# A change to a kernel

A Trainium2 kernel in Tile for eight cores. Each change is traced through the code before it is run; then its result is given, and at the end why.

## The inputs

From the reference program:

~~~python
kernel_name = 'mk_decoder_postln_d1_seqx_r4_33bc7c'
~~~

The reference program's inputs, by name, type and shape, before any split over the cores:

~~~text
x: bfloat16 [16, 256, 256]
ctx_2048: bfloat16 [16, 77, 512]
L0_attn_Wqkv: bfloat16 [256, 768]
L0_attn_Wproj: bfloat16 [256, 256]
L0_attn_bproj: bfloat16 [256]
L0_xattn_w_qkv: bfloat16 [768, 256]
L0_xattn_w_proj: bfloat16 [256, 256]
L0_xattn_b_proj: bfloat16 [256]
L0_ffn_router_w: bfloat16 [8, 256]
L0_ffn_router_b: bfloat16 [8]
L0_ffn_gate_w: bfloat16 [8, 1024, 256]
L0_ffn_up_w: bfloat16 [8, 1024, 256]
L0_ffn_down_w: bfloat16 [8, 256, 1024]
~~~

## The kernel

This version passes the check below.

~~~python
import contextlib
import concourse.bass as bass
import concourse.tile as tile
from concourse import mybir
FP32 = mybir.dt.float32
BF16 = mybir.dt.bfloat16
U32 = mybir.dt.uint32
AF = mybir.ActivationFunctionType
ALU = mybir.AluOpType
AX = mybir.AxisListType
B = 2
N = 256
C = 256
H = 16
D = 16
NC = 77
T = 4
E = 8
F = 1024
CAP = 96
MAIN = 64
REM = 32
EPS = 1e-5
GROUPS = [list(range(8))]
def input_shard_spec():
    all8 = ("core_a", "core_b", "hbm")
    return {
        "x": (all8, None, None),
        "ctx_2048": (all8, None, None),
        "L0_ffn_gate_w": (all8, None, None),
        "L0_ffn_up_w": (all8, None, None),
        "L0_ffn_down_w": (all8, None, None),
    }
def bc(ap, pos, n):
    v = ap.unsqueeze(pos)
    shape = list(v.shape)
    shape[pos] = n
    return v.to_broadcast(shape)
def kernel(tc, ins, outs):
    nc = tc.nc
    ins = {k: v[tuple(slice(None) for _ in v.shape)] for k, v in ins.items()}
    x, ctx = ins["x"], ins["ctx_2048"]
    out = outs[0][:, :, :]
    wqkv, wproj, bproj = ins["L0_attn_Wqkv"], ins["L0_attn_Wproj"], ins["L0_attn_bproj"]
    wqkv2, wproj2, bproj2 = ins["L0_xattn_w_qkv"], ins["L0_xattn_w_proj"], ins["L0_xattn_b_proj"]
    rw, rb = ins["L0_ffn_router_w"], ins["L0_ffn_router_b"]
    gw, uw, dw = ins["L0_ffn_gate_w"], ins["L0_ffn_up_w"], ins["L0_ffn_down_w"]
    with tc.sbuf_pool(name="sb", bufs=1) as sb, tc.psum_pool(name="ps", bufs=1) as ps, \
         tc.manual_schedule(engines={mybir.EngineType.PE, mybir.EngineType.Activation}):
        def tl(name, shape, dt=BF16, tag=None, bufs=1):
            return sb.tile(shape, dt, name=name, tag=tag or name, bufs=bufs)
        def bank(tag, shape, dt=FP32):
            return ps.tile(shape, dt, name=tag, tag=tag, bufs={"sc": 2, "av": 2, "m": 2}[tag])
        queue = []
        now = [0]
        def later(n, fn):
            queue.append((now[0] + n, len(queue), fn))
        def tick():
            now[0] += 1
            while True:
                due = [q for q in queue if q[0] <= now[0]]
                if not due:
                    return
                q = min(due, key=lambda q: q[:2])
                queue.remove(q)
                q[2]()
        def flush():
            while queue:
                tick()
        x_sb = [tl(f"x_sb{b}", [128, 2, C]) for b in range(B)]
        w_qkv = tl("w_qkv", [128, 2, 768])
        nc.sync.dma_start(x_sb[0][:], x[0].rearrange("(u p) c -> p u c", p=128))
        nc.scalar.dma_start(w_qkv[:], wqkv.rearrange("(k p) c -> p k c", p=128))
        nc.sync.dma_start(x_sb[1][:], x[1].rearrange("(u p) c -> p u c", p=128))
        raw = tl("raw", [128, 6144])
        gw_n = raw[:, 0:2048].rearrange("p (k c) -> p k c", c=C)
        uw_n = raw[:, 2048:4096].rearrange("p (k c) -> p k c", c=C)
        dw_n = raw[:, 4096:6144].rearrange("p (k c) -> p k c", c=F)
        nc.sync.dma_start(gw_n, gw.rearrange("e (k p) c -> p (e k) c", p=128))
        nc.scalar.dma_start(uw_n, uw.rearrange("e (k p) c -> p (e k) c", p=128))
        nc.sync.dma_start(dw_n, dw.rearrange("e (k p) c -> p (e k) c", p=128))
        w_proj = tl("w_proj", [128, 2, C])
        nc.scalar.dma_start(w_proj[:], wproj.rearrange("(k p) c -> p k c", p=128))
        bp_bc = tl("bp_bc", [128, C])
        nc.sync.dma_start(bp_bc[:], bproj.partition_broadcast(128))
        w2_n = tl("w2_n", [128, 6, C])
        nc.sync.dma_start(w2_n[:], wqkv2.rearrange("(k p) c -> p k c", p=128))
        ctx_sb = tl("ctx_sb", [NC, B, 512])
        nc.sync.dma_start(ctx_sb[:], ctx.rearrange("b m c -> m b c"))
        wp2_n = tl("wp2_n", [128, 2, C])
        nc.sync.dma_start(wp2_n[:], wproj2.rearrange("(k p) c -> p k c", p=128))
        bp2_bc = tl("bp2_bc", [128, C])
        nc.sync.dma_start(bp2_bc[:], bproj2.partition_broadcast(128))
        rw_n = tl("rw_n", [E, C])
        nc.sync.dma_start(rw_n[:], rw)
        rb_bc = tl("rb_bc", [128, E])
        nc.sync.dma_start(rb_bc[:], rb.partition_broadcast(128))
        ones = tl("ones", [128, 128])
        nc.vector.memset(ones[:], 1.0)
        warm = bank("av", [128, 512])
        for _ in range(20):
            nc.tensor.matmul(warm[:, 0:128], ones[:], ones[:], start=True, stop=True)
        ident = tl("ident", [128, 128])
        nc.gpsimd.affine_select(out=ident[:], in_=ones[:], pattern=[[-1, 128]], compare_op=ALU.is_equal,
                                fill=0.0, base=0, channel_multiplier=1)
        pidx = tl("pidx", [128, 1], mybir.dt.int32)
        nc.gpsimd.iota(pidx[:], pattern=[[0, 1]], base=0, channel_multiplier=1)
        nc.vector.tensor_scalar(pidx[:], pidx[:], 4, 1, op0=ALU.logical_shift_right, op1=ALU.bitwise_and)
        par = tl("par", [128, 2], FP32)
        nc.vector.tensor_copy(par[:, 1:2], pidx[:])
        nc.vector.tensor_scalar(par[:, 0:1], par[:, 1:2], -1.0, 1.0, op0=ALU.mult, op1=ALU.add)
        neghalf = tl("neghalf", [128, 1], FP32)
        nc.gpsimd.memset(neghalf[:], -0.5)
        KS = [0, 56, 120, 176]
        band = tl("band", [80, 4, 64])
        nc.gpsimd.memset(band[:], 1.0)
        for j in range(4):
            off = KS[j] - 64 * j
            nc.gpsimd.affine_select(out=band[:, j, :], in_=band[:, j, :], pattern=[[1, 64]], compare_op=ALU.is_ge,
                                    fill=0.0, base=8 - off, channel_multiplier=-1)
            nc.gpsimd.affine_select(out=band[:, j, :], in_=band[:, j, :], pattern=[[-1, 64]], compare_op=ALU.is_ge,
                                    fill=0.0, base=8 + off, channel_multiplier=1)
        v1 = [tl(f"v1{b}", [80, 4, H, 17]) for b in range(B)]
        v2 = [tl(f"v2{b}", [128, 2, H, 17]) for b in range(B)]
        ve = tl("ve", [NC, B, H, 17])
        for t_ in (v1[0], v1[1], v2[0], v2[1], ve):
            nc.gpsimd.memset(t_[:].rearrange("p a h e -> p (a h) e")[:, :, 16:17], 1.0)
        upper = tl("upper", [128, 128])
        nc.gpsimd.affine_select(out=upper[:], in_=ones[:], pattern=[[1, 128]], compare_op=ALU.is_gt,
                                fill=0.0, base=0, channel_multiplier=-1)
        iota_e = tl("iota_e", [128, E], FP32)
        nc.gpsimd.iota(iota_e[:], pattern=[[1, E]], base=0, channel_multiplier=0, allow_small_or_imprecise_dtypes=True)
        iota_s = tl("iota_s", [128, CAP])
        nc.gpsimd.iota(iota_s[:], pattern=[[1, CAP]], base=1, channel_multiplier=0, allow_small_or_imprecise_dtypes=True)
        x1b = [tl(f"x1b{b}", [128, 2, C], FP32) for b in range(B)]
        x1h = [tl(f"x1h{b}", [128, 2, C]) for b in range(B)]
        x2h = [tl(f"x2h{b}", [128, 2, C]) for b in range(B)]
        x2l = [tl(f"x2l{b}", [128, 2, C]) for b in range(B)]
        w_every = tl("w_every", [128, E, 6144])
        w_mine = tl("w_mine", [128, 6144])
        w2T = tl("w2T", [128, 2, 768])
        wp2T = tl("wp2T", [128, 2, C])
        rwT = tl("rwT", [128, 2, E])
        keT = tl("keT", [128, 2, 2, B, NC])
        def ln_stats(src):
            st = tl("st", [128, 6], FP32, bufs=4)
            nc.vector.bn_stats(st[:], src)
            mv = tl("mv", [128, 2], FP32, bufs=4)
            nc.vector.bn_aggr(mv[:], st[:])
            rs = tl("rs", [128, 1], FP32, bufs=4)
            nc.vector.tensor_scalar_add(rs[:], mv[:, 1:2], EPS)
            nc.gpsimd.tensor_tensor(rs[:], rs[:], neghalf[:], op=ALU.pow)
            return mv[:, 0:1], rs[:]
        def normalise(eng, dst, src, mr):
            eng.tensor_scalar(dst, src, mr[0], mr[1], op0=ALU.subtract, op1=ALU.mult)
        def weights():
            for wi, wn in enumerate((gw_n, uw_n)):
                for k in range(2):
                    pt = bank("m", [128, 1024], BF16)
                    for f in range(8):
                        nc.tensor.transpose(pt[:, f * 128:(f + 1) * 128], wn[:, f, k * 128:(k + 1) * 128], ident[:])
                    dst = w_mine[:, wi * 2048 + k * 1024: wi * 2048 + (k + 1) * 1024]
                    nc.vector.tensor_copy(dst[:, 0:640], pt[:, 0:640])
                    nc.scalar.copy(dst[:, 640:1024], pt[:, 640:1024])
                    yield
            for g in range(2):
                pt = bank("m", [128, 1024], BF16)
                for f4 in range(4):
                    f = g * 4 + f4
                    for k in range(2):
                        nc.tensor.transpose(pt[:, f4 * 256 + k * 128: f4 * 256 + (k + 1) * 128],
                                            dw_n[:, k, f * 128:(f + 1) * 128], ident[:])
                dst = w_mine[:, 4096 + g * 1024: 4096 + (g + 1) * 1024]
                nc.vector.tensor_copy(dst[:, 0:640], pt[:, 0:640])
                nc.scalar.copy(dst[:, 640:1024], pt[:, 640:1024])
                yield
            with tc.collective(replica_groups=GROUPS, shared_outs=[w_every[:]], sems=1) as cc:
                (recv,) = cc.sems
                inc = cc.remote_dma_broadcast_einops(w_every[:], w_mine[:], remote_sem=recv, repeat="R p f -> S p R f")
                cc.wait_inc(recv, inc, acquire=[w_every[:]])
            yield
        def setup2():
            for b in range(B):
                nc.gpsimd.tensor_copy(ve[:, b, :, 0:16], ctx_sb[:, b, 256:512].rearrange("m (h d) -> m h d", d=16))
            for k in range(2):
                pt = bank("m", [128, 1024], BF16)
                for m in range(6):
                    nc.tensor.transpose(pt[:, m * 128:(m + 1) * 128], w2_n[:, m, k * 128:(k + 1) * 128], ident[:])
                nc.vector.tensor_copy(w2T[:, k, :], pt[:, 0:768])
                yield
            pt = bank("m", [128, 1024], BF16)
            for k in range(2):
                for m in range(2):
                    nc.tensor.transpose(pt[:, k * 256 + m * 128:k * 256 + (m + 1) * 128], wp2_n[:, m, k * 128:(k + 1) * 128], ident[:])
                nc.tensor.transpose(pt[:, 512 + k * 8:512 + k * 8 + 8], rw_n[:, k * 128:(k + 1) * 128], ident[0:E, 0:E])
            nc.vector.tensor_copy(wp2T[:].rearrange("p k c -> p (k c)"), pt[:, 0:512])
            nc.vector.tensor_copy(rwT[:].rearrange("p k c -> p (k c)"), pt[:, 512:528])
            yield
            pt = bank("m", [128, 1024], BF16)
            for a in range(2):
                for b in range(B):
                    o = (a * 2 + b) * 128
                    nc.tensor.transpose(pt[:, o:o + NC], ctx_sb[:, b, a * 128:(a + 1) * 128], ident[0:NC, 0:NC])
            ptv = pt[:, 0:512].rearrange("p (a b m) -> p a b m", a=2, b=2)[:, :, :, 0:NC]
            for pr in range(2):
                nc.vector.tensor_scalar_mul(keT[:, :, pr, :, :], ptv, par[:, pr:pr + 1])
            yield
        def to_T(src):
            xT = tl("xT", [128, 2, 256], bufs=2)
            pt = bank("m", [128, 2, 2, 128], BF16)
            for k in range(2):
                for u in range(2):
                    nc.tensor.transpose(pt[:, k, u, :], src[:, u, k * 128:(k + 1) * 128], ident[:])
            nc.vector.tensor_copy(xT[:], pt[:].rearrange("p k u t -> p k (u t)"))
            return xT
        def project_q(xT, w):
            qT = tl("qT", [128, 2, 256], bufs=2)
            pq = bank("m", [128, 2, 256])
            for a in range(2):
                for k in range(2):
                    nc.tensor.matmul(pq[:, a, :], w[:, k, a * 128:(a + 1) * 128], xT[:, k, :], start=k == 0, stop=k == 1)
            nc.scalar.copy(qT[:], pq[:])
            return qT
        def project_k(xT, w):
            kT = [tl(f"kT{pr}", [128, 2, 256], bufs=2) for pr in range(2)]
            pq = bank("m", [128, 2, 256])
            for a in range(2):
                for k in range(2):
                    nc.tensor.matmul(pq[:, a, :], w[:, k, 256 + a * 128:256 + (a + 1) * 128], xT[:, k, :], start=k == 0, stop=k == 1)
            nc.vector.tensor_scalar_mul(kT[0][:], pq[:], par[:, 0:1])
            nc.scalar.mul(kT[1][:], pq[:], par[:, 1:2])
            return kT
        def attn_tail(av, w, resid, done):
            avv = av[:, 0:H * 17].rearrange("p (h e) -> p h e", e=17)
            rc = tl("rc", [128, H], FP32, bufs=4)
            nc.vector.reciprocal(rc[:], avv[:, :, 16])
            ao = tl("ao", [128, H, 16], bufs=2)
            nc.vector.tensor_mul(ao[:], avv[:, :, 0:16], bc(rc[:], 2, 16))
            def step2():
                pt = bank("m", [128, 2, 128], BF16)
                for k in range(2):
                    nc.tensor.transpose(pt[:, k, :], ao[:].rearrange("p h d -> p (h d)")[:, k * 128:(k + 1) * 128], ident[:])
                aoT = tl("aoT", [128, 2, 128], bufs=2)
                nc.vector.tensor_copy(aoT[:], pt[:])
                def step3():
                    pp = bank("m", [128, C])
                    for k in range(2):
                        nc.tensor.matmul(pp[:], aoT[:, k, :], w[:, k, :], start=k == 0, stop=k == 1)
                    y = tl("y", [128, C], FP32, bufs=2)
                    nc.vector.tensor_add(y[:], pp[:], resid)
                    done(y, ln_stats(y[:]))
                later(1, step3)
            later(1, step2)
        def p1_proj(b, st):
            for u in range(2):
                nc.gpsimd.tensor_add(x1b[b][:, u, :], x_sb[b][:, u, :], bp_bc[:])
            xT = to_T(x_sb[b])
            yield
            st["q"] = project_q(xT, w_qkv)
            yield
            st["k"] = project_k(xT, w_qkv)
            yield
            for jp in range(2):
                pv = bank("m", [128, 2, 256])
                for j2 in range(2):
                    c0 = KS[jp * 2 + j2]
                    for k in range(2):
                        nc.tensor.matmul(pv[0:80, j2, :], xT[:, k, c0:c0 + 80], w_qkv[:, k, 512:768], start=k == 0, stop=k == 1)
                for j2 in range(2):
                    (nc.vector.tensor_copy if j2 else nc.scalar.copy)(
                        v1[b][:, 2 * jp + j2, :, 0:16], pv[0:80, j2].rearrange("p (h d) -> p h d", d=16))
                yield
        def p1_attn(b, st):
            qT, kT = st["q"], st["k"]
            for jp in range(2):
                cell = {}
                for rp in range(2):
                    sc = bank("sc", [128, 2, 4, 2, 64])
                    for a in range(4):
                        blk, pr = divmod(a, 2)
                        for j2 in range(2):
                            j = jp * 2 + j2
                            for i2 in range(2):
                                i = rp * 2 + i2
                                nc.tensor.matmul(sc[0:80, i2, a, j2, :],
                                                 kT[pr][32 * i:32 * i + 32, blk, KS[j]:KS[j] + 80],
                                                 qT[32 * i:32 * i + 32, blk, 64 * j:64 * j + 64],
                                                 start=True, stop=True, tile_position=(32 * i, 0))
                    pT = tl("pT", [128, 1024], bufs=3)
                    pv = pT[0:80].rearrange("p (a q) -> p a q", a=8)
                    nc.scalar.activation(pv, sc[0:80].rearrange("p i a j q -> p (i a) (j q)"), AF.Exp, scale=0.25)
                    nc.vector.tensor_mul(pv, pv, bc(band[:, 2 * jp:2 * jp + 2, :].rearrange("p j q -> p (j q)"), 1, 8))
                    def do_av(rp=rp, pv=pv, jp=jp, cell=cell):
                        if rp == 0:
                            cell["av"] = bank("av", [128, 512])
                        av = cell["av"]
                        for i2 in range(2):
                            for a in range(4):
                                blk, pr = divmod(a, 2)
                                h = blk * 8 + 2 * (rp * 2 + i2) + pr
                                for j2 in range(2):
                                    nc.tensor.matmul(av[64 * j2:64 * j2 + 64, h * 17:(h + 1) * 17],
                                                     pv[:, i2 * 4 + a, 64 * j2:64 * j2 + 64],
                                                     v1[b][:, jp * 2 + j2, h, :], start=True, stop=True, tile_position=(0, 64 * j2))
                        if rp == 1:
                            def done(y, mr, u=jp):
                                normalise(nc.vector, x1h[b][:, u, :], y[:], mr)
                                normalise(nc.gpsimd, x1b[b][:, u, :], y[:], mr)
                                nc.gpsimd.tensor_add(x1b[b][:, u, :], x1b[b][:, u, :], bp2_bc[:])
                            attn_tail(av, w_proj, x1b[b][:, jp, :], done)
                    later(2, do_av)
                    tick()
                    yield
        def p2_proj(b, st):
            x1T = to_T(x1h[b])
            yield
            st["q"] = project_q(x1T, w2T)
            yield
            st["k"] = project_k(x1T, w2T)
            yield
            pv = bank("m", [128, 2, 256])
            for u in range(2):
                for k in range(2):
                    nc.tensor.matmul(pv[:, u, :], x1T[:, k, u * 128:(u + 1) * 128], w2T[:, k, 512:768], start=k == 0, stop=k == 1)
            for u in range(2):
                (nc.scalar.copy if u else nc.vector.tensor_copy)(
                    v2[b][:, u, :, 0:16], pv[:, u, :].rearrange("p (h d) -> p h d", d=16))
            yield
        def p2_attn(b, st):
            qT, kT = st["q"], st["k"]
            cell = {}
            first = [True, True]
            for kb in range(3):
                kp = NC if kb == 0 else 128
                for blk in range(2):
                    for rp in range(2):
                        sc = bank("sc", [128, 2, 2, 256])
                        for pr in range(2):
                            for i2 in range(2):
                                i = rp * 2 + i2
                                if kb == 0:
                                    lhs = keT[32 * i:32 * i + 32, blk, pr, b, :]
                                else:
                                    lhs = kT[pr][32 * i:32 * i + 32, blk, (kb - 1) * 128:kb * 128]
                                nc.tensor.matmul(sc[0:kp, i2, pr, :], lhs, qT[32 * i:32 * i + 32, blk, :],
                                                 start=True, stop=True, tile_position=(32 * i, 0))
                        pT = tl("pT", [128, 1024], bufs=3)
                        nc.scalar.activation(pT[0:kp], sc[0:kp].rearrange("p i a q -> p (i a q)"), AF.Exp, scale=0.25)
                        def do_av(kb=kb, kp=kp, blk=blk, rp=rp, pT=pT):
                            if not cell:
                                cell["av"] = [bank("av", [128, 512]) for _ in range(2)]
                            for i2 in range(2):
                                for pr in range(2):
                                    h = blk * 8 + 2 * (rp * 2 + i2) + pr
                                    vv = ve[:, b, h, :] if kb == 0 else v2[b][:, kb - 1, h, :]
                                    for u in range(2):
                                        o = (i2 * 2 + pr) * 256 + u * 128
                                        nc.tensor.matmul(cell["av"][u][:, h * 17:(h + 1) * 17], pT[0:kp, o:o + 128], vv,
                                                         start=first[u], stop=kb == 2, skip_group_check=True)
                                        first[u] = False
                            if kb == 2 and blk == 1 and rp == 1:
                                for u in range(2):
                                    def done(y, mr, u=u):
                                        normalise(nc.vector, x2h[b][:, u, :], y[:], mr)
                                        x2f = tl("x2f", [128, C], FP32, bufs=2)
                                        normalise(nc.gpsimd, x2f[:], y[:], mr)
                                        nc.gpsimd.tensor_sub(x2l[b][:, u, :], x2f[:], x2h[b][:, u, :])
                                    attn_tail(cell["av"][u], wp2T, x1b[b][:, u, :], done)
                        later(2, do_av)
                        tick()
                        yield
        def route(b, st):
            lgp = bank("m", [128, 2, E])
            for u in range(2):
                pt = bank("m", [128, 2, 2, 128], BF16)
                for s, src in enumerate((x2h[b], x2l[b])):
                    for k in range(2):
                        nc.tensor.transpose(pt[:, s, k, :], src[:, u, k * 128:(k + 1) * 128], ident[:])
                x2T = tl("x2T", [128, 2, 2, 128], bufs=2)
                nc.vector.tensor_copy(x2T[:], pt[:])
                yield
                for n in range(4):
                    nc.tensor.matmul(lgp[:, u, :], x2T[:, n // 2, n % 2, :], rwT[:, n % 2, :], start=n == 0, stop=n == 3)
            lg = tl("lg", [128, 2, E], FP32)
            nc.vector.tensor_add(lg[:], lgp[:], bc(rb_bc[:], 1, 2))
            m8 = tl("m8", [128, 2, 8], FP32)
            i8 = tl("i8", [128, 2, 8], U32)
            for u in range(2):
                nc.vector.max(m8[:, u, :], lg[:, u, :])
                nc.vector.max_index(i8[:, u, :], m8[:, u, :], lg[:, u, :])
            i8f = tl("i8f", [128, 2, 2], FP32)
            nc.vector.tensor_copy(i8f[:], i8[:, :, 0:2])
            oh1 = tl("oh1", [128, 2, E], FP32)
            oh2 = tl("oh2", [128, 2, E], FP32)
            nc.vector.tensor_tensor(oh1[:], bc(iota_e[:], 1, 2), bc(i8f[:, :, 0], 2, E), op=ALU.is_equal)
            nc.vector.tensor_tensor(oh2[:], bc(iota_e[:], 1, 2), bc(i8f[:, :, 1], 2, E), op=ALU.is_equal)
            A = tl("A", [128, 2, E])
            nc.vector.tensor_add(A[:], oh1[:], oh2[:])
            yield
            pos = bank("m", [128, 2, E])
            nc.tensor.matmul(pos[:], upper[:], A[:], start=True, stop=False, skip_group_check=True)
            nc.tensor.matmul(pos[:, 1, :], ones[:], A[:, 0, :], start=False, stop=True, skip_group_check=True)
            posm = tl("posm", [128, 2, E])
            nc.vector.scalar_tensor_tensor(posm[:], pos[:], 1.0, A[:], op0=ALU.add, op1=ALU.mult)
            P_t = tl("P_t", [128, 2, 768], tag="w_qkv")
            Pm = P_t[:, :, 0:512].rearrange("p u (e s) -> p u e s", e=E)
            Pr = P_t[:, :, 512:768].rearrange("p u (e s) -> p u e s", e=E)
            for u in range(2):
                nc.vector.tensor_tensor(Pm[:, u], bc(iota_s[:, 0:MAIN], 1, E), bc(posm[:, u, :], 2, MAIN), op=ALU.is_equal)
                nc.vector.tensor_tensor(Pr[:, u], bc(iota_s[:, MAIN:CAP], 1, E), bc(posm[:, u, :], 2, REM), op=ALU.is_equal)
            d = tl("d", [128, 2], FP32)
            nc.gpsimd.tensor_sub(d[:], m8[:, :, 0], m8[:, :, 1])
            th = tl("th", [128, 2], FP32)
            nc.scalar.activation(th[:], d[:], AF.Tanh, scale=0.5)
            gate = tl("gate", [128, 2, E], FP32)
            nc.gpsimd.tensor_sub(oh1[:], oh1[:], oh2[:])
            nc.gpsimd.tensor_mul(gate[:], oh1[:], bc(th[:], 2, E))
            nc.gpsimd.tensor_add(gate[:], gate[:], A[:])
            gateb = tl("gateb", [128, 2, E])
            nc.gpsimd.tensor_scalar_mul(gateb[:], gate[:], 0.5)
            G_t = tl("G_t", [128, 6, C], tag="w2_n")
            G_v = G_t[:].rearrange("p a c -> p (a c)").rearrange("p (u f) -> p u f", u=2)
            Gm = G_v[:, :, 0:512].rearrange("p u (e s) -> p u e s", e=E)
            Gr = G_v[:, :, 512:768].rearrange("p u (e s) -> p u e s", e=E)
            for u in range(2):
                nc.gpsimd.tensor_mul(Gm[:, u], Pm[:, u], bc(gateb[:, u, :], 2, MAIN))
                nc.gpsimd.tensor_mul(Gr[:, u], Pr[:, u], bc(gateb[:, u, :], 2, REM))
            st["G"] = Gm, Gr
            yield
            xg = tl("xg", [128, 2, E, CAP], bufs=2)
            st["xg"] = xg
            for P, n, s0 in ((Pm, MAIN, 0), (Pr, REM, MAIN)):
                for k in range(2):
                    px = bank("m", [128, E, n])
                    for u in range(2):
                        nc.tensor.matmul(px[:], x2h[b][:, u, k * 128:(k + 1) * 128], P[:, u].rearrange("p e s -> p (e s)"),
                                         start=u == 0, stop=u == 1)
                    (nc.vector.tensor_copy if k or b == 0 else nc.scalar.copy)(xg[:, k, :, s0:s0 + n], px[:])
                    yield
        def weights_T(b, st):
            Gm, Gr = st["G"]
            WT = tl("WT", [128, 6, 256], bufs=2)
            st["WT"] = WT
            for c in range(6):
                pt = bank("m", [128, 256], BF16)
                for u in range(2):
                    src = Gm[:, u, 2 * c:2 * c + 2, :] if c < 4 else Gr[:, u, 4 * (c - 4):4 * (c - 4) + 4, :]
                    nc.tensor.transpose(pt[:, u * 128:(u + 1) * 128], src.rearrange("p e s -> p (e s)"), ident[:])
                (nc.scalar.copy if b else nc.vector.tensor_copy)(WT[:, c, :], pt[:])
                yield
        def ffn(b, st):
            xg = st["xg"]
            cell = {}
            hts = {}
            def scatter(c, ysb, last):
                if not cell:
                    acc = cell["acc"] = bank("av", [128, 2, C])
                    for s, src in enumerate((x2h[b], x2l[b])):
                        nc.tensor.matmul(acc[:].rearrange("p u c -> p (u c)"), ident[:], src[:].rearrange("p u c -> p (u c)"),
                                         start=s == 0, stop=False, skip_group_check=True)
                for u in range(2):
                    nc.tensor.matmul(cell["acc"][:, u, :], st["WT"][:, c, u * 128:(u + 1) * 128], ysb[:],
                                     start=False, stop=last, skip_group_check=True)
            def down(c):
                es = [2 * c, 2 * c + 1] if c < 4 else range(4 * (c - 4), 4 * (c - 4) + 4)
                s0, n = (0, MAIN) if c < 4 else (MAIN, REM)
                yp = bank("m", [128, C])
                for f in range(8):
                    for q, e in enumerate(es):
                        nc.tensor.matmul(yp[n * q:n * q + n, :], hts[e][:, f, s0:s0 + n],
                                         w_every[:, e, 4096 + f * 256:4096 + (f + 1) * 256],
                                         start=f == 0, stop=f == 7, tile_position=(0, n * q), skip_group_check=True)
                ysb = tl("ysb", [128, C], bufs=3)
                nc.scalar.copy(ysb[:], yp[:])
                later(1, lambda: scatter(c, ysb, c == 5))
            for e in range(E):
                hT = tl("hT", [128, 8, CAP], bufs=6)
                hts[e] = hT
                for f2 in range(2):
                    gu = bank("sc", [128, 2, 512])
                    guv = gu[:, :, 0:4 * CAP].rearrange("p w (q s) -> p w q s", q=4)
                    for w in range(2):
                        for q in range(4):
                            f = f2 * 4 + q
                            for k in range(2):
                                o = w * 2048 + k * 1024 + f * 128
                                nc.tensor.matmul(guv[:, w, q, :], w_every[:, e, o:o + 128], xg[:, k, e, :], start=k == 0, stop=k == 1)
                    sg = tl("sg", [128, 4, CAP], bufs=2)
                    nc.scalar.activation(sg[:], guv[:, 0], AF.Silu)
                    nc.vector.tensor_mul(hT[:, 4 * f2:4 * f2 + 4, :], sg[:], guv[:, 1])
                    if f2 == 1 and e % 2:
                        later(2, lambda c=e // 2: down(c))
                    if f2 == 1 and e % 4 == 3:
                        later(3, lambda c=4 + e // 4: down(c))
                    tick()
                    yield
            st["cell"] = cell
        every = {}
        def finish(b, st):
            acc = st["cell"]["acc"]
            res = tl("res", [128, 2, C], bufs=2)
            for u in range(2):
                mr = ln_stats(acc[:, u, :])
                normalise(nc.vector, res[:, u, :], acc[:, u, :], mr)
            ev_t = tl(f"every{b}", [128, 6144], tag="raw" if b == 0 else "w_mine")
            ev = ev_t[:, 0:16 * C].rearrange("p (r f) -> p r f", r=8)
            with tc.collective(replica_groups=GROUPS, shared_outs=[ev], sems=1) as cc:
                (recv,) = cc.sems
                inc = cc.remote_dma_broadcast_einops(ev, res[:].rearrange("p t c -> p (t c)"), remote_sem=recv,
                                                     repeat="R p f -> S p R f")
                cc.wait_inc(recv, inc, acquire=[ev])
            ov = out.rearrange("(r b) (u p) c -> b u p r c", b=2, p=128)
            ev4 = ev.rearrange("p r (t c) -> p r t c", c=C)
            for u in range(2):
                (nc.scalar if b and u else nc.sync).dma_start(ov[b, u], ev4[:, :, u, :])
            yield
        s1, s2, s3 = [{}, {}], [{}, {}], [{}, {}]
        def idle(n):
            for _ in range(n):
                yield
        def chain(*gs):
            for g in gs:
                yield from g
        def interleave(main, side, per=1):
            for _ in main:
                for _ in range(per):
                    next(side, None)
            for _ in side:
                pass
        for _ in p1_proj(0, s1[0]):
            pass
        interleave(p1_attn(0, s1[0]), p1_proj(1, s1[1]))
        interleave(p1_attn(1, s1[1]), chain(weights(), setup2(), p2_proj(0, s2[0])), 2)
        interleave(p2_attn(0, s2[0]), chain(idle(5), p2_proj(1, s2[1])))
        interleave(p2_attn(1, s2[1]), chain(idle(10), route(0, s3[0]), weights_T(0, s3[0])), 2)
        interleave(ffn(0, s3[0]), chain(idle(5), route(1, s3[1]), weights_T(1, s3[1])))
        interleave(ffn(1, s3[1]), chain(idle(5), finish(0, s3[0])))
        flush()
        for _ in finish(1, s3[1]):
            pass
~~~

## The check

Each version is built for the chip and then run in the instruction-level simulator with its race detector on. The run must end, and the outputs must be finite and agree with the reference within bounds. A version can fail by a data race, a semaphore race, a deadlock, NaN or inf, wrong values, a read of memory that it has not written, or a refusal by the build. The simulator fills memory that was never written with NaN and refuses most reads of bytes that still belong to an earlier tile. Tile gives a tile its slot at its first write; tiles of one tag take their slots in the order in which the code first writes them, while other ready work may be reordered; a deadlock over slots is found when the kernel is built. The race detector takes semaphore waits and drains, with what follows from them, as order. Queue order serves between TensorE's matmuls and transposes, except in the row-tile case below; on another engine it does not order a compute instruction's write after an earlier compute instruction's read, whatever the distance. It also counts as data races, when nothing orders them, two engines on one PSUM bank and 32-partition quadrant, reads included; two matmuls from different row tiles of one tiling mode into one bank and quadrant; and two Pool instructions in which different Q7 cores both read or both write the same 16 partitions, the cores being counted from each operand's start partition. A wait on an engine's compute instruction covers its earlier compute instructions. Most reads of SBUF or PSUM bytes last written under another tensor's name are refused, padding included.

## Change 1, to the kernel above

~~~diff
--- before.py
+++ after.py
@@ -103,12 +103,11 @@
         ident = tl("ident", [128, 128])
         nc.gpsimd.affine_select(out=ident[:], in_=ones[:], pattern=[[-1, 128]], compare_op=ALU.is_equal,
                                 fill=0.0, base=0, channel_multiplier=1)
-        pidx = tl("pidx", [128, 1], mybir.dt.int32)
-        nc.gpsimd.iota(pidx[:], pattern=[[0, 1]], base=0, channel_multiplier=1)
-        nc.vector.tensor_scalar(pidx[:], pidx[:], 4, 1, op0=ALU.logical_shift_right, op1=ALU.bitwise_and)
-        par = tl("par", [128, 2], FP32)
-        nc.vector.tensor_copy(par[:, 1:2], pidx[:])
-        nc.vector.tensor_scalar(par[:, 0:1], par[:, 1:2], -1.0, 1.0, op0=ALU.mult, op1=ALU.add)
+        hmask = tl("hmask", [128, 8])
+        nc.gpsimd.affine_select(out=hmask[:], in_=ones[:, 0:8], pattern=[[-16, 8]], compare_op=ALU.is_ge,
+                                fill=0.0, base=0, channel_multiplier=1)
+        nc.gpsimd.affine_select(out=hmask[:], in_=hmask[:], pattern=[[16, 8]], compare_op=ALU.is_ge,
+                                fill=0.0, base=15, channel_multiplier=-1)
         neghalf = tl("neghalf", [128, 1], FP32)
         nc.gpsimd.memset(neghalf[:], -0.5)
         KS = [0, 56, 120, 176]
@@ -136,12 +135,13 @@
         x1h = [tl(f"x1h{b}", [128, 2, C]) for b in range(B)]
         x2h = [tl(f"x2h{b}", [128, 2, C]) for b in range(B)]
         x2l = [tl(f"x2l{b}", [128, 2, C]) for b in range(B)]
-        w_every = tl("w_every", [128, E, 6144])
+        w_gu = tl("w_gu", [128, E, 4096])
+        w_dn = tl("w_dn", [128, E, 2048])
         w_mine = tl("w_mine", [128, 6144])
         w2T = tl("w2T", [128, 2, 768])
         wp2T = tl("wp2T", [128, 2, C])
         rwT = tl("rwT", [128, 2, E])
-        keT = tl("keT", [128, 2, 2, B, NC])
+        keT = tl("keT", [128, 2, B, NC])
         def ln_stats(src):
             st = tl("st", [128, 6], FP32, bufs=4)
             nc.vector.bn_stats(st[:], src)
@@ -153,6 +153,11 @@
             return mv[:, 0:1], rs[:]
         def normalise(eng, dst, src, mr):
             eng.tensor_scalar(dst, src, mr[0], mr[1], op0=ALU.subtract, op1=ALU.mult)
+        def broadcast(dst, src):
+            with tc.collective(replica_groups=GROUPS, shared_outs=[dst], sems=1) as cc:
+                (recv,) = cc.sems
+                inc = cc.remote_dma_broadcast_einops(dst, src, remote_sem=recv, repeat="R p f -> S p R f")
+                cc.wait_inc(recv, inc, acquire=[dst])
         def weights():
             for wi, wn in enumerate((gw_n, uw_n)):
                 for k in range(2):
@@ -163,6 +168,7 @@
                     nc.vector.tensor_copy(dst[:, 0:640], pt[:, 0:640])
                     nc.scalar.copy(dst[:, 640:1024], pt[:, 640:1024])
                     yield
+            broadcast(w_gu[:], w_mine[:, 0:4096])
             for g in range(2):
                 pt = bank("m", [128, 1024], BF16)
                 for f4 in range(4):
@@ -174,10 +180,7 @@
                 nc.vector.tensor_copy(dst[:, 0:640], pt[:, 0:640])
                 nc.scalar.copy(dst[:, 640:1024], pt[:, 640:1024])
                 yield
-            with tc.collective(replica_groups=GROUPS, shared_outs=[w_every[:]], sems=1) as cc:
-                (recv,) = cc.sems
-                inc = cc.remote_dma_broadcast_einops(w_every[:], w_mine[:], remote_sem=recv, repeat="R p f -> S p R f")
-                cc.wait_inc(recv, inc, acquire=[w_every[:]])
+            broadcast(w_dn[:], w_mine[:, 4096:6144])
             yield
         def setup2():
             for b in range(B):
@@ -202,8 +205,7 @@
                     o = (a * 2 + b) * 128
                     nc.tensor.transpose(pt[:, o:o + NC], ctx_sb[:, b, a * 128:(a + 1) * 128], ident[0:NC, 0:NC])
             ptv = pt[:, 0:512].rearrange("p (a b m) -> p a b m", a=2, b=2)[:, :, :, 0:NC]
-            for pr in range(2):
-                nc.vector.tensor_scalar_mul(keT[:, :, pr, :, :], ptv, par[:, pr:pr + 1])
+            nc.vector.tensor_copy(keT[:], ptv)
             yield
         def to_T(src):
             xT = tl("xT", [128, 2, 256], bufs=2)
@@ -213,22 +215,25 @@
                     nc.tensor.transpose(pt[:, k, u, :], src[:, u, k * 128:(k + 1) * 128], ident[:])
             nc.vector.tensor_copy(xT[:], pt[:].rearrange("p k u t -> p k (u t)"))
             return xT
-        def project_q(xT, w):
-            qT = tl("qT", [128, 2, 256], bufs=2)
+        def project_q(xT, w, b):
+            q = tl("q", [128, 2, 256])
             pq = bank("m", [128, 2, 256])
             for a in range(2):
                 for k in range(2):
                     nc.tensor.matmul(pq[:, a, :], w[:, k, a * 128:(a + 1) * 128], xT[:, k, :], start=k == 0, stop=k == 1)
-            nc.scalar.copy(qT[:], pq[:])
-            return qT
+            nc.scalar.copy(q[:], pq[:])
+            qm_t = tl("qm", [128, 6144], tag="raw") if b else tl("qm", [128, 4096])
+            qm = qm_t[:, 0:4096].rearrange("p (a h q) -> p a h q", a=2, h=8)
+            for a in range(2):
+                nc.vector.tensor_mul(qm[:, a], bc(q[:, a, :], 1, 8), bc(hmask[:], 2, 256))
+            return qm
         def project_k(xT, w):
-            kT = [tl(f"kT{pr}", [128, 2, 256], bufs=2) for pr in range(2)]
+            kT = tl("kT", [128, 2, 256], bufs=2)
             pq = bank("m", [128, 2, 256])
             for a in range(2):
                 for k in range(2):
                     nc.tensor.matmul(pq[:, a, :], w[:, k, 256 + a * 128:256 + (a + 1) * 128], xT[:, k, :], start=k == 0, stop=k == 1)
-            nc.vector.tensor_scalar_mul(kT[0][:], pq[:], par[:, 0:1])
-            nc.scalar.mul(kT[1][:], pq[:], par[:, 1:2])
+            nc.scalar.copy(kT[:], pq[:])
             return kT
         def attn_tail(av, w, resid, done):
             avv = av[:, 0:H * 17].rearrange("p (h e) -> p h e", e=17)
@@ -256,7 +261,7 @@
                 nc.gpsimd.tensor_add(x1b[b][:, u, :], x_sb[b][:, u, :], bp_bc[:])
             xT = to_T(x_sb[b])
             yield
-            st["q"] = project_q(xT, w_qkv)
+            st["q"] = project_q(xT, w_qkv, b)
             yield
             st["k"] = project_k(xT, w_qkv)
             yield
@@ -274,35 +279,26 @@
             qT, kT = st["q"], st["k"]
             for jp in range(2):
                 cell = {}
-                for rp in range(2):
-                    sc = bank("sc", [128, 2, 4, 2, 64])
-                    for a in range(4):
-                        blk, pr = divmod(a, 2)
-                        for j2 in range(2):
-                            j = jp * 2 + j2
-                            for i2 in range(2):
-                                i = rp * 2 + i2
-                                nc.tensor.matmul(sc[0:80, i2, a, j2, :],
-                                                 kT[pr][32 * i:32 * i + 32, blk, KS[j]:KS[j] + 80],
-                                                 qT[32 * i:32 * i + 32, blk, 64 * j:64 * j + 64],
-                                                 start=True, stop=True, tile_position=(32 * i, 0))
+                for blk in range(2):
+                    sc = bank("sc", [128, 2, 8, 64])
+                    for j2 in range(2):
+                        j = jp * 2 + j2
+                        nc.tensor.matmul(sc[0:80, j2], kT[:, blk, KS[j]:KS[j] + 80], qT[:, blk, :, 64 * j:64 * j + 64],
+                                         start=True, stop=True)
                     pT = tl("pT", [128, 1024], bufs=3)
-                    pv = pT[0:80].rearrange("p (a q) -> p a q", a=8)
-                    nc.scalar.activation(pv, sc[0:80].rearrange("p i a j q -> p (i a) (j q)"), AF.Exp, scale=0.25)
-                    nc.vector.tensor_mul(pv, pv, bc(band[:, 2 * jp:2 * jp + 2, :].rearrange("p j q -> p (j q)"), 1, 8))
-                    def do_av(rp=rp, pv=pv, jp=jp, cell=cell):
-                        if rp == 0:
+                    pv = pT[0:80].rearrange("p (j h q) -> p j h q", j=2, h=8)
+                    nc.scalar.activation(pv, sc[0:80], AF.Exp, scale=0.25)
+                    nc.vector.tensor_mul(pv, pv, bc(band[:, 2 * jp:2 * jp + 2, :], 2, 8))
+                    def do_av(blk=blk, pv=pv, jp=jp, cell=cell):
+                        if blk == 0:
                             cell["av"] = bank("av", [128, 512])
                         av = cell["av"]
-                        for i2 in range(2):
-                            for a in range(4):
-                                blk, pr = divmod(a, 2)
-                                h = blk * 8 + 2 * (rp * 2 + i2) + pr
-                                for j2 in range(2):
-                                    nc.tensor.matmul(av[64 * j2:64 * j2 + 64, h * 17:(h + 1) * 17],
-                                                     pv[:, i2 * 4 + a, 64 * j2:64 * j2 + 64],
-                                                     v1[b][:, jp * 2 + j2, h, :], start=True, stop=True, tile_position=(0, 64 * j2))
-                        if rp == 1:
+                        for h8 in range(8):
+                            h = blk * 8 + h8
+                            for j2 in range(2):
+                                nc.tensor.matmul(av[64 * j2:64 * j2 + 64, h * 17:(h + 1) * 17], pv[:, j2, h8, :],
+                                                 v1[b][:, jp * 2 + j2, h, :], start=True, stop=True, tile_position=(0, 64 * j2))
+                        if blk == 1:
                             def done(y, mr, u=jp):
                                 normalise(nc.vector, x1h[b][:, u, :], y[:], mr)
                                 normalise(nc.gpsimd, x1b[b][:, u, :], y[:], mr)
@@ -314,7 +310,7 @@
         def p2_proj(b, st):
             x1T = to_T(x1h[b])
             yield
-            st["q"] = project_q(x1T, w2T)
+            st["q"] = project_q(x1T, w2T, b)
             yield
             st["k"] = project_k(x1T, w2T)
             yield
@@ -333,32 +329,26 @@
             for kb in range(3):
                 kp = NC if kb == 0 else 128
                 for blk in range(2):
-                    for rp in range(2):
-                        sc = bank("sc", [128, 2, 2, 256])
-                        for pr in range(2):
-                            for i2 in range(2):
-                                i = rp * 2 + i2
-                                if kb == 0:
-                                    lhs = keT[32 * i:32 * i + 32, blk, pr, b, :]
-                                else:
-                                    lhs = kT[pr][32 * i:32 * i + 32, blk, (kb - 1) * 128:kb * 128]
-                                nc.tensor.matmul(sc[0:kp, i2, pr, :], lhs, qT[32 * i:32 * i + 32, blk, :],
-                                                 start=True, stop=True, tile_position=(32 * i, 0))
+                    for hh in range(2):
+                        sc = bank("sc", [128, 4, 256])
+                        lhs = keT[:, blk, b, :] if kb == 0 else kT[:, blk, (kb - 1) * 128:kb * 128]
+                        for h2 in range(2):
+                            h0 = hh * 4 + h2 * 2
+                            nc.tensor.matmul(sc[0:kp, 2 * h2:2 * h2 + 2, :], lhs, qT[:, blk, h0:h0 + 2, :], start=True, stop=True)
                         pT = tl("pT", [128, 1024], bufs=3)
-                        nc.scalar.activation(pT[0:kp], sc[0:kp].rearrange("p i a q -> p (i a q)"), AF.Exp, scale=0.25)
-                        def do_av(kb=kb, kp=kp, blk=blk, rp=rp, pT=pT):
+                        nc.scalar.activation(pT[0:kp], sc[0:kp].rearrange("p h q -> p (h q)"), AF.Exp, scale=0.25)
+                        def do_av(kb=kb, kp=kp, blk=blk, hh=hh, pT=pT):
                             if not cell:
                                 cell["av"] = [bank("av", [128, 512]) for _ in range(2)]
-                            for i2 in range(2):
-                                for pr in range(2):
-                                    h = blk * 8 + 2 * (rp * 2 + i2) + pr
-                                    vv = ve[:, b, h, :] if kb == 0 else v2[b][:, kb - 1, h, :]
-                                    for u in range(2):
-                                        o = (i2 * 2 + pr) * 256 + u * 128
-                                        nc.tensor.matmul(cell["av"][u][:, h * 17:(h + 1) * 17], pT[0:kp, o:o + 128], vv,
-                                                         start=first[u], stop=kb == 2, skip_group_check=True)
-                                        first[u] = False
-                            if kb == 2 and blk == 1 and rp == 1:
+                            for h4 in range(4):
+                                h = blk * 8 + hh * 4 + h4
+                                vv = ve[:, b, h, :] if kb == 0 else v2[b][:, kb - 1, h, :]
+                                for u in range(2):
+                                    o = h4 * 256 + u * 128
+                                    nc.tensor.matmul(cell["av"][u][:, h * 17:(h + 1) * 17], pT[0:kp, o:o + 128], vv,
+                                                     start=first[u], stop=kb == 2, skip_group_check=True)
+                                    first[u] = False
+                            if kb == 2 and blk == 1 and hh == 1:
                                 for u in range(2):
                                     def done(y, mr, u=u):
                                         normalise(nc.vector, x2h[b][:, u, :], y[:], mr)
@@ -439,7 +429,8 @@
                     yield
         def weights_T(b, st):
             Gm, Gr = st["G"]
-            WT = tl("WT", [128, 6, 256], bufs=2)
+            WT_t = tl("WT", [128, 2, 768], tag="WT" if b else "w2T")
+            WT = WT_t[:].rearrange("p a c -> p (a c)").rearrange("p (a c) -> p a c", c=256)
             st["WT"] = WT
             for c in range(6):
                 pt = bank("m", [128, 256], BF16)
@@ -468,7 +459,7 @@
                 for f in range(8):
                     for q, e in enumerate(es):
                         nc.tensor.matmul(yp[n * q:n * q + n, :], hts[e][:, f, s0:s0 + n],
-                                         w_every[:, e, 4096 + f * 256:4096 + (f + 1) * 256],
+                                         w_dn[:, e, f * 256:(f + 1) * 256],
                                          start=f == 0, stop=f == 7, tile_position=(0, n * q), skip_group_check=True)
                 ysb = tl("ysb", [128, C], bufs=3)
                 nc.scalar.copy(ysb[:], yp[:])
@@ -484,7 +475,7 @@
                             f = f2 * 4 + q
                             for k in range(2):
                                 o = w * 2048 + k * 1024 + f * 128
-                                nc.tensor.matmul(guv[:, w, q, :], w_every[:, e, o:o + 128], xg[:, k, e, :], start=k == 0, stop=k == 1)
+                                nc.tensor.matmul(guv[:, w, q, :], w_gu[:, e, o:o + 128], xg[:, k, e, :], start=k == 0, stop=k == 1)
                     sg = tl("sg", [128, 4, CAP], bufs=2)
                     nc.scalar.activation(sg[:], guv[:, 0], AF.Silu)
                     nc.vector.tensor_mul(hT[:, 4 * f2:4 * f2 + 4, :], sg[:], guv[:, 1])
@@ -498,17 +489,13 @@
         every = {}
         def finish(b, st):
             acc = st["cell"]["acc"]
-            res = tl("res", [128, 2, C], bufs=2)
+            res = tl("res", [128, 2, C], tag=f"x_sb{b}")
             for u in range(2):
                 mr = ln_stats(acc[:, u, :])
                 normalise(nc.vector, res[:, u, :], acc[:, u, :], mr)
             ev_t = tl(f"every{b}", [128, 6144], tag="raw" if b == 0 else "w_mine")
             ev = ev_t[:, 0:16 * C].rearrange("p (r f) -> p r f", r=8)
-            with tc.collective(replica_groups=GROUPS, shared_outs=[ev], sems=1) as cc:
-                (recv,) = cc.sems
-                inc = cc.remote_dma_broadcast_einops(ev, res[:].rearrange("p t c -> p (t c)"), remote_sem=recv,
-                                                     repeat="R p f -> S p R f")
-                cc.wait_inc(recv, inc, acquire=[ev])
+            broadcast(ev, res[:].rearrange("p t c -> p (t c)"))
             ov = out.rearrange("(r b) (u p) c -> b u p r c", b=2, p=128)
             ev4 = ev.rearrange("p r (t c) -> p r t c", c=C)
             for u in range(2):
~~~

### Trace

1. The hunks, in diff order.
 - `pidx` and `par` go; `hmask` [128, 8] BF16 comes from two Pool `affine_select` calls.
 - `w_every` splits into `w_gu` [128, 8, 4096] and `w_dn` [128, 8, 2048]; `keT` loses its `pr` axis.
 - `broadcast()` is a helper: a collective with one semaphore.
 - `weights()` broadcasts 0:4096 after the gate and up halves, then 4096:6144.
 - `setup2` copies `keT` with one `tensor_copy`.
 - `project_q` writes `q` (tag `q`, one slot), then `qm`: tag `qm` for b=0, tag `raw` for b=1.
 - `project_k` returns a single `kT`.
 - `p1_attn` and `p2_attn` use full 128-row score matmuls over `qm`; pT layouts change.
 - `WT` uses tag `w2T` for b=0 and `WT` for b=1; `down` and `ffn` read `w_dn` and `w_gu`.
 - `res` uses tag `x_sb{b}`; `finish` calls `broadcast`.

2. `hmask`. The first select keeps p - 16h >= 0, the second 15 - p + 16h >= 0. Column 0 is one for p 0..15, column 7 for 112..127. Head h of a 128-channel block owns channels 16h..16h+15, so the mask is right. Both selects use the same partitions per Q7 core, and the second reads the first in place; Tile tracks that dependence. It closes.

3. Scores. In `p1_attn` the output `sc[0:80, j2]` has 8*64 = 512 fp32, exactly one bank, and the moving operand is [128, 8, 64]. Masked channels contribute zero, so each head sums its own 16 channels. At h8=3, blk=1, h = 11, and `v1[b][:, jp*2+j2, 11, :]` is that head. In `p2_attn`, h0 takes 0, 2, 4, 6; two heads of 256 fill one bank, and h4*256 + u*128 picks head h4 in pT. The numbering agrees. The band broadcast `bc(band[...], 2, 8)` is [80, 2, 8, 64], which matches `pv`. Row tiles are gone, so no row-tile pair shares a bank there. These close.

4. Space, in bytes per partition with 32-byte rounding. Weights and inputs, constants and value tiles up to `iota_s`: 35328. x1b, x1h, x2h, x2l: 10240, giving 45568. `w_gu` 65536 and `w_dn` 32768: 143872. `w_mine` 12288: 156160. w2T, wp2T, rwT, keT: 4768, giving 160928. LN statistics 384, xT 2048, q 1024, qm 8192, kT 2048: 174624. rc 256, ao and aoT 2048, y 2048, pT 6144: 185120. x2f and x2T 4096, router smalls 576: 189792. xg 6144, WT 3072, ysb 1536, hT 9216, sg 1536: 211296. The Trainium skill's SBUF page leaves about 208 KiB, so it fits with about 1500 left. The previous version by the same count is 211936, so the change shrinks it. No space refusal follows.

5. The tag `raw`, one slot (`bufs=1`). Its tenants in first-write order: `raw` itself (three DMA loads at the start), then `qm` of b=1 in phase 1, `qm` of b=1 in phase 2, then `every0`. Question: are all readers of `raw` done, or able to finish, before `qm` of b=1 must be written?
 The readers of `raw` are the PE transposes in `weights()`: `wn[:, f, k * 128:(k + 1) * 128]` for gw_n and uw_n, and `dw_n[:, k, f * 128:(f + 1) * 128]`.
 The driver is:
 `interleave(p1_attn(0, s1[0]), p1_proj(1, s1[1]))`
 `interleave(p1_attn(1, s1[1]), chain(weights(), setup2(), p2_proj(0, s2[0])), 2)`.
 `p1_attn(0)` yields four times and `p1_proj(1)` five; the trailing `for _ in side` exhausts it. So `project_q(xT, w_qkv, 1)` is traced in the first of these lines, with `qm_t = tl("qm", [128, 6144], tag="raw")` and two `tensor_mul` writes by VectorE. `weights()` has not yet started there.

6. Following that to the engines. The slot goes to `qm` at its first write, so that write waits until the first `raw` tile is released, and release depends on every accessor, including the `weights()` transposes traced later. The write is on VectorE, whose order is free to change. PE is listed in `tc.manual_schedule(engines={PE, Activation})`, so its instructions keep code order.
 In the second line `interleave` advances main first. `p1_attn(1)` at jp=0, blk=0 issues `nc.tensor.matmul(sc[0:80, j2], kT[:, blk, ...], qT[:, blk, :, 64 * j:64 * j + 64], ...)`, with `qT = st["q"]` being that `qm`. Only after its yield does `next(side)` run the first transposes of gw_n.
 On the PE queue, therefore: score matmul reading qm(b=1), then the transposes reading raw. The cycle is: score matmul waits for the `qm` write; the `qm` write waits for `raw`'s release; the release waits for the transposes; the transposes stand behind the score matmul.

7. Could the cycle be escaped? A second slot for `raw` does not exist: `tl` defaults to `bufs=1`. The transposes cannot move ahead, as PE order is manual. Reassigning the transposes to another engine is not available, since they are `nc.tensor.transpose`. Even the last dw_n transposes, in `g=1`, lie after several main steps, so the release is later still. The cycle stands on every schedule, and is a slot deadlock met while building.

8. The other tags. `qm` for b=0: phase 1 is read by `p1_attn(0)` only, complete in PE order before `p2_proj(0)` is traced, so it closes. `q`, one slot: readers are the two VectorE multiplies right after its write. For b=1 this same wait is caught behind `raw`: phase 2's `q` of b=0 needs the stuck multiplies, a consequence of the finding rather than a separate fault.

9. `WT` of b=0 on `w2T`: the last w2T read is in `p2_proj(1)`, traced during `p2_attn(0)`, before `weights_T(0)`. `res` on `x_sb{b}`: x_sb is last read in `p1_proj`. `every0` on `raw`: the phase-2 `qm` of b=1 is last read in `p2_attn(1)`, before `finish(0)`. `every1` on `w_mine` comes after both broadcasts have read it. These close.

10. Broadcast split. `w_gu` takes columns 0:4096 with o = w*2048 + k*1024 + f*128, at most 3968 + 128 = 4096. `w_dn` takes f*256 up to 2048. Each helper call takes its own semaphore, and each destination is acquired separately, so no shared increment is visible.

11. Weighing. Arithmetic, banks and space hold. The one fault found is certain on every schedule: `qm` of b=1 takes the slot of `raw` while the transposes of `raw` stand behind its own reader on PE. The forecast is a deadlock over slots, found when the kernel is built.

Verdict before the run: it deadlocks (chance of passing: 3 in 100).

### Result

The version deadlocked.

~~~text
concourse.bass_interp.DeadlockException: Deadlock detected!
Tile qm_284 (needed by I-285, InstTensorTensor from kernel.py::228) is waiting for a slot of tag 'raw' of pool 'sb' (bufs=1); all of that tag's slots are held by raw_108.
If the tiles on a line above must be live at the same time, raise bufs= for their tag or give some of them another tag.
Core 0, ins I-363, InstMatmult from kernel.py::286 deadlocked waiting for instruction I-285, InstTensorTensor from kernel.py::228 to complete in instruction I-363
Core 0, ins I-364, InstMatmult from kernel.py::286 deadlocked waiting for instruction I-285, InstTensorTensor from kernel.py::228 to complete in instruction I-364
Core 0, ins I-364, InstMatmult from kernel.py::286 deadlocked waiting for instruction I-363, InstMatmult from kernel.py::286 to start in instruction I-364
Core 0, ins I-366, InstActivation from kernel.py::290 deadlocked waiting for instruction I-363, InstMatmult from kernel.py::286 to complete in instruction I-366
Core 0, ins I-366, InstActivation from kernel.py::290 deadlocked waiting for instruction I-364, InstMatmult from kernel.py::286 to complete in instruction I-366
Core 0, ins I-367, InstTensorTensor from kernel.py::291 deadlocked waiting for instruction I-366, InstActivation from kernel.py::290 to complete in instruction I-367
Core 0, ins I-369, InstMatmult from kernel.py::253 deadlocked waiting for instruction I-364, InstMatmult from kernel.py::286 to start in instruction I-369
Core 0, ins I-370, InstMatmult from kernel.py::253 deadlocked waiting for instruction I-369, InstMatmult from kernel.py::253 to start in instruction I-370
Core 0, ins I-372, InstTensorTensor from kernel.py::255 deadlocked waiting for instruction I-370, InstMatmult from kernel.py::253 to complete in instruction I-372
Core 0, ins I-374, InstBNStats from kernel.py::147 deadlocked waiting for instruction I-372, InstTensorTenso
~~~

## Trying a fix

Steps 5 and 6 found it: `qm_284`, written by I-285 in `p1_proj(1)`, needs the `raw` slot held by `raw_108`, while I-363 and I-364 read `qm` ahead of the `weights()` transposes. Phase 1 of b=1 needs another tag; `w_dn` is unwritten until those readers are traced.

~~~diff
--- before.py
+++ after.py
@@ -223,6 +223,10 @@
                     nc.tensor.matmul(pq[:, a, :], w[:, k, a * 128:(a + 1) * 128], xT[:, k, :], start=k == 0, stop=k == 1)
             nc.scalar.copy(q[:], pq[:])
-            qm_t = tl("qm", [128, 6144], tag="raw") if b else tl("qm", [128, 4096])
-            qm = qm_t[:, 0:4096].rearrange("p (a h q) -> p a h q", a=2, h=8)
+            if b and w is w_qkv:
+                qm_t = tl("qm", [128, E, 2048], tag="w_dn")
+                qm = qm_t[:, 0:2, :].rearrange("p a (h q) -> p a h q", h=8)
+            else:
+                qm_t = tl("qm", [128, 6144], tag="raw") if b else tl("qm", [128, 4096])
+                qm = qm_t[:, 0:4096].rearrange("p (a h q) -> p a h q", a=2, h=8)
             for a in range(2):
                 nc.vector.tensor_mul(qm[:, a], bc(q[:, a, :], 1, 8), bc(hmask[:], 2, 256))
~~~

The `w_dn` broadcast is traced at the seventh side step, after all four score steps of `p1_attn(1)`, so the borrowed slot has no reader behind the broadcast. Phase 2 of b=1 still takes `raw`, after the transposes. The space total does not change. The new risk is that peers write into a slot with earlier local readers, but `every0` and `every1` already rely on that. A fault hidden elsewhere in the change weighs somewhat more. Chance of passing: 83 in 100.

The patched version passed the check.

The run confirms that the deadlock is gone and that no second fault follows for the check; the patched version was not run on a chip. The patch cures the fault: b=1's phase-1 `qm` no longer needs `raw`. It gives up some freedom: the incoming `w_dn` broadcast must wait until the last score matmuls of `p1_attn(1)` have read `qm`. The rest of the change stays, and no printed line shows another place to mend.

## Why change 1 failed

A tag with one slot serves its next tenant only when every accessor of the earlier tenant can finish, and an engine kept in code order cannot bring a later accessor forward. The first half comes from the stated Tile rules and `bufs=1`, the second from `tc.manual_schedule`. Before the change these lines were protected because `qT` had its own tag with two slots, and `raw` had no other tenant before `finish`.

On a chip. The build stops while the instructions are being ordered, so no program exists and nothing reaches a chip.

The trace in hindsight. The forecast was right, and steps 5 and 6 decided it.

Step 1 says too much in "pT layouts change": only `p1_attn`'s layout changes, while in `p2_attn` head `i2 * 2 + pr` sat where `h4` sits now. Recounted: the space total of 211296 bytes, about 1500 under the limit of about 208 KiB; five yields in `p1_proj` against four in `p1_attn`; the largest `o` of 3968.

Step 8's link from `q` to the stuck multiplies follows from the code and is not visible in the printed part of the message. The space, mask and tag-reuse closures in steps 2, 4 and 9 are supported by the patched version, which passed with those lines kept and only phase 1 of b=1 moved off `raw`.

To carry over. When a tile is moved onto a tag with one slot, find every accessor of the earlier tenant. Check that each one on an engine kept in code order is traced before the first instruction of that engine that depends, directly or through others, on the new tenant.
